# A change to a kernel

A Trainium2 kernel in Tile for eight cores. Each change is traced through the code before it is run; then its result is given, and at the end why.

## The inputs

From the reference program:

~~~python
kernel_name = 'mk_xattn_ffn_d2_seqx_r2_599342'
~~~

The reference program's inputs, by name, type and shape, before any split over the cores:

~~~text
x: bfloat16 [8, 100, 512]
ctx_1024: bfloat16 [8, 722, 512]
L0_xattn_w_q: bfloat16 [512, 512]
L0_xattn_w_k: bfloat16 [512, 512]
L0_xattn_w_v: bfloat16 [512, 512]
L0_xattn_w_o: bfloat16 [512, 512]
L0_ffn_gate_w: bfloat16 [8, 512]
L0_ffn_balance_bias: bfloat16 [8]
L0_ffn_w1: bfloat16 [8, 1024, 512]
L0_ffn_w2: bfloat16 [8, 512, 1024]
L1_xattn_Wq: bfloat16 [512, 512]
L1_xattn_bq: bfloat16 [512]
L1_xattn_Wk: bfloat16 [512, 512]
L1_xattn_bk: bfloat16 [512]
L1_xattn_Wv: bfloat16 [512, 512]
L1_xattn_bv: bfloat16 [512]
L1_xattn_Wo: bfloat16 [512, 512]
L1_xattn_bo: bfloat16 [512]
L1_ffn_Wg: bfloat16 [8, 512]
L1_ffn_ln_scale: bfloat16 [8, 512]
L1_ffn_ln_bias: bfloat16 [8, 512]
L1_ffn_W1: bfloat16 [8, 512, 128]
L1_ffn_b1: bfloat16 [8, 128]
L1_ffn_W2: bfloat16 [8, 128, 512]
L1_ffn_b2: bfloat16 [8, 512]
~~~

## The kernel

This version passes the check below. Lines that stand in the diff are not repeated here, as marked.

~~~python
from concourse import mybir, bass
from concourse.masks import make_identity
BF = mybir.dt.bfloat16
F32 = mybir.dt.float32
U32 = mybir.dt.uint32
AF = mybir.ActivationFunctionType
OP = mybir.AluOpType
AX = mybir.AxisListType
ET = mybir.EngineType
CORES = ("core_a", "core_b", "hbm")
T = 100
D = 512
NK = 722
NKP = 768
KL = NK - 640
HK = 361
NH = 16
E = 8
GROUPS = [list(range(8))]
SCALE = 1.0 / (32.0 ** 0.5)
SHIFT = 32.0
SUM_LO, SUM_HI = 1e-28, 1e34
def input_shard_spec():
    return {
        "x": (CORES, None, None),
        "ctx_1024": (CORES, None, None),
        "L0_ffn_w1": (CORES, None, None),
        "L0_ffn_w2": (CORES, None, None),
    }
def kernel(tc, ins, outs):
    nc = tc.nc
    with tc.sbuf_pool(name="sb", bufs=1) as sb, \
         tc.sbuf_pool(name="rot", bufs=2) as rot, \
         tc.psum_pool(name="ps", bufs=1) as ps, \
# ... lines 35 to 44 stand in the diff
        return t
    ctx = ins["ctx_1024"]
    CA = 368
    ctxT = sb.tile([128, 4, NKP], BF, name="ctxT")
    nc.sync.dma_start_transpose(out=ctxT[:, :, 0:CA], in_=ctx[0, 0:CA, :])
    wk0 = [load_t(ins["L0_xattn_w_k"][0:256, :], 256, "wk0a")]
    xb = sb.tile([T, D], BF, name="xb")
    nc.scalar.dma_start(out=xb[:], in_=ins["x"][0])
    ct2 = sb.tile([2, D], BF, name="ct2")
    nc.scalar.dma_start(out=ct2[:], in_=ctx[0, 720:722, :])
    nc.sync.dma_start_transpose(out=ctxT[:, :, CA:720], in_=ctx[0, CA:720, :])
    wq0 = [load_t(ins["L0_xattn_w_q"][0:256, :], 256, "wq0a")]
    wk0.append(load_t(ins["L0_xattn_w_k"][256:512, :], 256, "wk0b"))
# ... lines 58 to 67 stand in the diff
    nc.sync.dma_start(out=W1f[:], in_=ins["L1_ffn_W1"].rearrange("e (p k) h -> p e k h", k=4))
    W2f = sb.tile([128, E, D], BF, name="W2f")
    nc.sync.dma_start(out=W2f[:], in_=ins["L1_ffn_W2"].rearrange("e h d -> h e d"))
# ... lines 71 to 84 stand in the diff
    small2 = sb.tile([20, 128], BF, name="small2")
# ... lines 86 to 91 stand in the diff
    nc.gpsimd.dma_start(out=b2[:], in_=ins["L1_ffn_b2"][:, :])
    bal = sb.tile([1, E], BF, name="bal")
# ... lines 94 to 153 stand in the diff
    class Attn:
        def __init__(self, l, qT, kT, v, w, resid, bias_row, strided):
            self.l, self.qT, self.kT, self.v, self.w = l, qT, kT, v, w
            self.resid, self.bias_row, self.strided = resid, bias_row, strided
            self.oT = sb.tile([128, 4, T], BF, name="oT" + l)
            self.at = sb.tile([T, NH, 32], BF, name="at" + l)
            self.rec = sb.tile([T, NH], F32, name="rec" + l)
# ... lines 161 to 236 stand in the diff
            with tc.For_i(0, 4) as g:
                gs = bass.ds(g, 1)
                qg = rot.tile([128, T], BF, name="qg_fb", bufs=1)
                kg = rot.tile([128, NK], BF, name="kg_fb", bufs=1)
                vg = rot.tile([128, 6, 4, 33], BF, name="vg_fb", bufs=1)
                ag = rot.tile([T, 128], BF, name="ag_fb", bufs=1)
                nc.vector.tensor_copy(qg[:], self.qT[:, gs, :].rearrange("p a t -> p (a t)"))
                nc.vector.tensor_copy(kg[:], self.kT[:, gs, 0:NK].rearrange("p a t -> p (a t)"))
# ... lines 245 to 270 stand in the diff
                                         start=(i == 0), stop=(i == 5))
                    nc.vector.tensor_scalar(ag[:, rows], o[0:T, 0:32], sm[:], None, op0=OP.mult)
# ... lines 273 to 349 stand in the diff
    with tc.collective(replica_groups=GROUPS, shared_outs=[xall[:]], sems=1) as cc:
        (recv,) = cc.sems
        inc = cc.remote_dma_broadcast_einops(xall[:], xT1[:].rearrange("p k t -> p (k t)"), remote_sem=recv,
# ... lines 353 to 359 stand in the diff
    nc.vector.tensor_copy(lg0[:], p[0:T, 0:E])
    m8 = sb.tile([T, 8], F32, name="m8")
    i8 = sb.tile([T, 8], U32, name="i8")
    nc.vector.max_with_indices(m8[:], i8[:], lg0[:])
    ex = sb.tile([T, 2], F32, name="ex")
    nc.scalar.activation(ex[:], m8[:, 0:2], AF.Exp, scale=-1.0)
    i8f = sb.tile([T, 8], F32, name="i8f")
    nc.vector.tensor_copy(i8f[:], i8[:])
    sg = sb.tile([T, 2], F32, name="sg")
    nc.vector.tensor_scalar(sg[:], ex[:], 1.0, None, op0=OP.add)
    nc.vector.reciprocal(sg[:], sg[:])
    den = sb.tile([T, 1], F32, name="den")
    nc.vector.tensor_scalar(den[:], sg[:, 0:1], sg[:, 1:2], 1e-6, op0=OP.add, op1=OP.add)
    nc.vector.reciprocal(den[:], den[:])
    nc.vector.tensor_scalar(sg[:], sg[:], den[:], None, op0=OP.mult)
    c0 = sb.tile([T, E], F32, name="c0")
    c1 = sb.tile([T, E], F32, name="c1")
    nc.vector.tensor_scalar(c0[:], iota8[:], i8f[:, 0:1], sg[:, 0:1], op0=OP.is_equal, op1=OP.mult)
# ... lines 378 to 415 stand in the diff
            (recv,) = cc.sems
            inc = cc.remote_dma_broadcast_einops(yall[:].rearrange("p r k t -> p r (k t)"),
                                                 yT[:].rearrange("p r k t -> p r (k t)"), remote_sem=recv,
                                                 rearrange="R p S f -> S p R f")
            cc.wait_inc(recv, inc, acquire=[yall[:]])
    def combine(p, yall, dts):
        for s, dt in enumerate(dts):
            for e in range(E):
                nc.tensor.matmul(p[0:T, s * 128:(s + 1) * 128], lhsT=yall[:, e, s, :], rhs=ident[:],
                                 start=(e == 0), stop=(e == E - 1))
        cols = slice(dts[0] * 128, (dts[-1] + 1) * 128)
        nc.vector.tensor_tensor(x2[:, cols], p[0:T, 0:128 * len(dts)], x1[:, cols], op=OP.add)
        for dt in dts:
            nc.vector.bn_stats(st2[:, dt, :], x2[:, dt * 128:(dt + 1) * 128])
    parts = ((0, 1, 2), (3,))
    yTs = [sb.tile([128, E, len(d), T], BF, name=f"yT{i}") for i, d in enumerate(parts)]
    yalls = [sb.tile([128, E, len(d), T], BF, name=f"yall{i}") for i, d in enumerate(parts)]
    for s, dt in enumerate(parts[0]):
        y_piece(dt, yTs[0], s)
# ... lines 435 to 507 stand in the diff
    nc.vector.tensor_copy(lg1[:], p[0:T, 0:E])
    n8 = sb.tile([T, 8], F32, name="n8")
    j8 = sb.tile([T, 8], U32, name="j8")
# ... lines 511 to 541 stand in the diff
        x4 = sb.tile([T, HD], BF, name=f"x4{half}")
        nc.vector.tensor_tensor(x4[:], p[0:T, 0:HD], x3[:, cols], op=OP.add)
        oall = sb.tile([128, E, HD], BF, name=f"oall{half}")
        with tc.collective(replica_groups=GROUPS, shared_outs=[oall[0:T]], sems=1, stream=f"out{half}") as cc:
            (recv,) = cc.sems
            inc = cc.remote_dma_broadcast_einops(oall[0:T], x4[:], remote_sem=recv, repeat="R p f -> S p R f")
            cc.wait_inc(recv, inc, acquire=[oall[0:T]])
        nc.sync.dma_start(out=outs[0][:, :, cols].rearrange("r p f -> p r f"), in_=oall[0:T])
~~~

## The check

Each version is built for the chip and then run in the instruction-level simulator with its race detector on. The run must end, and the outputs must be finite and agree with the reference within bounds. A version can fail by a data race, a semaphore race, a deadlock, NaN or inf, wrong values, a read of memory that it has not written, or a refusal by the build. The simulator fills memory that was never written with NaN and refuses most reads of bytes that still belong to an earlier tile. Tile gives a tile its slot at its first write; tiles of one tag take their slots in the order in which the code first writes them, while other ready work may be reordered; a deadlock over slots is found when the kernel is built. The race detector takes semaphore waits and drains, with what follows from them, as order. Queue order serves between TensorE's matmuls and transposes, except in the row-tile case below; on another engine it does not order a compute instruction's write after an earlier compute instruction's read, whatever the distance. It also counts as data races, when nothing orders them, two engines on one PSUM bank and 32-partition quadrant, reads included; two matmuls from different row tiles of one tiling mode into one bank and quadrant; and two Pool instructions in which different Q7 cores both read or both write the same 16 partitions, the cores being counted from each operand's start partition. A wait on an engine's compute instruction covers its earlier compute instructions. Most reads of SBUF or PSUM bytes last written under another tensor's name are refused, padding included.

## Change 1, to the kernel above

~~~diff
--- before.py
+++ after.py
@@ -35,10 +35,10 @@
          tc.manual_schedule(engines={ET.PE, ET.Activation, ET.DVE, ET.Pool}):
         body(tc, nc, ins, outs, sb, rot, ps)
 def body(tc, nc, ins, outs, sb, rot, ps):
-    def big():
-        return ps.tile([128, 2, 512], F32, name="big", tag="big", bufs=3)
-    def gen(shape=(128, 512), dt=F32):
-        return ps.tile(list(shape), dt, name="gen", tag="gen", bufs=2)
+    def one(shape=(128, 512), dt=F32):
+        return ps.tile(list(shape), dt, name="one", tag="one", bufs=4)
+    def three():
+        return ps.tile([128, 3, 512], F32, name="three", tag="three", bufs=1)
     def load_t(src, rows, name):
         t = sb.tile([128, src.shape[-1] // 128, rows], BF, name=name)
         nc.sync.dma_start_transpose(out=t[:], in_=src)
@@ -58,10 +58,10 @@
     wq0.append(load_t(ins["L0_xattn_w_q"][256:512, :], 256, "wq0b"))
     wv0 = load_t(ins["L0_xattn_w_v"][:, :], 512, "wv0")
     wo0 = load_t(ins["L0_xattn_w_o"][:, :], 512, "wo0")
-    wk1 = load_t(ins["L1_xattn_Wk"][:, :], 512, "wk1")
+    wv1 = load_t(ins["L1_xattn_Wv"][:, :], 512, "wv1")
     w1T = load_t(ins["L0_ffn_w1"][0], 1024, "w1T")
     w2T = load_t(ins["L0_ffn_w2"][0], 512, "w2T")
-    wv1 = load_t(ins["L1_xattn_Wv"][:, :], 512, "wv1")
+    wk1 = load_t(ins["L1_xattn_Wk"][:, :], 512, "wk1")
     wq1 = load_t(ins["L1_xattn_Wq"][:, :], 512, "wq1")
     wo1 = load_t(ins["L1_xattn_Wo"][:, :], 512, "wo1")
     W1f = sb.tile([128, E, 4, 128], BF, name="W1f")
@@ -71,14 +71,12 @@
     nc.scalar.preload_act_table_set("natural_log_exp_and_others")
     ident = sb.tile([128, 128], BF, name="ident")
     make_identity(nc, ident[:])
-    eps = sb.tile([128, 1], F32, name="eps")
-    nc.gpsimd.memset(eps[:], 1e-5)
     ones = sb.tile([128, 512], BF, name="ones")
     nc.vector.memset(ones[:], 1.0)
     nc.vector.memset(ctxT[:, :, NK:NKP], 0.0)
-    pts = [sb.tile([128, 4, 6, 128], BF, name=f"pt{i}") for i in range(3)]
+    pts = [sb.tile([128, 12, 128], BF, name=f"pt{i}") for i in range(6)]
     for t in pts:
-        nc.vector.memset(t[:, :, :, T:128], 0.0)
+        nc.vector.memset(t[:, :, T:128], 0.0)
     small = sb.tile([32, D], BF, name="small")
     for i, nm in enumerate(("L0_ffn_gate_w", "L1_ffn_Wg", "L1_ffn_ln_scale", "L1_ffn_ln_bias")):
         nc.gpsimd.dma_start(out=small[8 * i:8 * i + 8, :], in_=ins[nm][:, :])
@@ -86,6 +84,12 @@
     for i, nm in enumerate(("L1_xattn_bq", "L1_xattn_bk", "L1_xattn_bv")):
         nc.gpsimd.dma_start(out=small2[4 * i:4 * i + 4, :], in_=ins[nm][:].rearrange("(a b) -> a b", b=128))
     nc.gpsimd.dma_start(out=small2[12:20, :], in_=ins["L1_ffn_b1"][:, :])
+    k0, k1 = [sb.tile([128, 4, NKP], BF, name=n) for n in ("k0", "k1")]
+    v0, v1 = [sb.tile([128, 6, NH, 33], BF, name=n) for n in ("v0", "v1")]
+    for k in (k0, k1):
+        nc.gpsimd.memset(k[:, :, NK:NKP], 0.0)
+    for v in (v0, v1):
+        nc.gpsimd.memset(v[:, :, :, 32:33], 1.0)
     bo_row = sb.tile([1, D], BF, name="bo_row")
     nc.gpsimd.dma_start(out=bo_row[:], in_=ins["L1_xattn_bo"][:].rearrange("(a b) -> a b", a=1))
     b2 = sb.tile([8, D], BF, name="b2")
@@ -94,60 +98,64 @@
     nc.gpsimd.dma_start(out=bal[:], in_=ins["L0_ffn_balance_bias"][:].rearrange("(a b) -> a b", a=1))
     iota8 = sb.tile([T, E], F32, name="iota8")
     nc.gpsimd.iota(iota8[:], pattern=[[1, E]], base=0, channel_multiplier=0, allow_small_or_imprecise_dtypes=True)
-    k0, k1 = [sb.tile([128, 4, NKP], BF, name=n) for n in ("k0", "k1")]
-    v0, v1 = [sb.tile([128, 6, NH, 33], BF, name=n) for n in ("v0", "v1")]
-    for k in (k0, k1):
-        nc.gpsimd.memset(k[:, :, NK:NKP], 0.0)
-    for v in (v0, v1):
-        nc.gpsimd.memset(v[:, :, :, 32:33], 1.0)
-    def rstd_of(mv):
+    def warm(n):
+        p = one()
+        for i in range(n):
+            nc.tensor.matmul(p[:], lhsT=ones[:, 0:128], rhs=ones[:], start=True, stop=True)
+    def ln_stats(stats):
+        mv = rot.tile([T, 2], F32, name="bnmv")
+        nc.vector.bn_aggr(mv[:], stats[:].rearrange("p a b -> p (a b)"))
         lv = rot.tile([T, 1], F32, name="bnlv")
-        nc.scalar.activation(lv[:], mv[:, 1:2], AF.Ln, bias=eps[0:T, :])
+        nc.scalar.activation(lv[:], mv[:, 1:2], AF.Ln, bias=1e-5)
         rstd = rot.tile([T, 1], F32, name="rstd")
         nc.scalar.activation(rstd[:], lv[:], AF.Exp, scale=-0.5)
-        return rstd
-    def ln_apply(src, stats, xh):
-        mv = rot.tile([T, 2], F32, name="bnmv")
-        nc.vector.bn_aggr(mv[:], stats[:].rearrange("p a b -> p (a b)"))
-        rstd = rstd_of(mv)
+        return mv, rstd
+    def ln_apply(src, mv, rstd, xh):
         nc.vector.tensor_scalar(xh[:], src, mv[:, 0:1], rstd[:], op0=OP.subtract, op1=OP.mult)
     def transpose_x(xh, xT, strided=False):
-        p = gen([128, 4, T], BF)
+        p = one([128, 4, T], BF)
         for k in range(4):
             s = xh[:, bass.ds(k, 128, step=4)] if strided else xh[:, k * 128:(k + 1) * 128]
             nc.tensor.transpose(p[:, k, :], s, ident[0:T, 0:T])
         nc.vector.tensor_copy(xT[:], p[:])
-    def q_piece(q, xT, w, o, n, wo, bias):
-        p = gen([128, n, T])
+    def q_piece(q, xT, w, o, n, bias):
+        p = one([128, n, T])
         for i in range(n):
             for k in range(4):
-                nc.tensor.matmul(p[:, i, :], lhsT=w[:, k, wo + 128 * i:wo + 128 * i + 128], rhs=xT[:, k, :],
+                nc.tensor.matmul(p[:, i, :], lhsT=w[:, k, 128 * i:128 * i + 128], rhs=xT[:, k, :],
                                  start=(k == 0), stop=(k == 3))
         if bias is None:
             nc.vector.tensor_copy(q[:, o:o + n, :], p[:])
         else:
             nc.vector.tensor_tensor(q[:, o:o + n, :], p[:], bias[:, o:o + n].unsqueeze(2).to_broadcast([128, n, T]),
                                     op=OP.add)
-    def k_piece(kT, o, w, wo, bias):
-        p = big()
+    def k_mm(c, w, wo):
+        p = one()
+        for k in range(4):
+            nc.tensor.matmul(p[:, 0:HK], lhsT=w[:, k, wo:wo + 128], rhs=ctxT[:, k, HK * c:HK * c + HK],
+                             start=(k == 0), stop=(k == 3))
+        return p
+    def k_ev(kT, o, c, p, bias, eng):
+        dst = kT[:, o, HK * c:HK * c + HK]
+        if bias is None:
+            nc.vector.tensor_copy(dst, p[:, 0:HK])
+        elif eng == "act":
+            nc.scalar.activation(dst, p[:, 0:HK], AF.Identity, bias=bias[:, o:o + 1])
+        else:
+            nc.vector.tensor_scalar(dst, p[:, 0:HK], bias[:, o:o + 1], None, op0=OP.add)
+    def k_piece(kT, o, w, wo, bias, eng):
         for c in range(2):
-            for k in range(4):
-                nc.tensor.matmul(p[:, c, 0:HK], lhsT=w[:, k, wo:wo + 128],
-                                 rhs=ctxT[:, k, HK * c:HK * c + HK], start=(k == 0), stop=(k == 3))
-        dst = kT[:, o, 0:NK].rearrange("p (c t) -> p c t", c=2)
-        if bias is None:
-            nc.vector.tensor_copy(dst, p[:, :, 0:HK])
-        else:
-            nc.scalar.activation(dst, p[:, :, 0:HK], AF.Identity, bias=bias[:, o:o + 1])
-    def v_piece(v, i, w, act):
-        p = big()
-        for c in range(2):
-            for k in range(4):
-                nc.tensor.matmul(p[:, c, :], lhsT=ctxT[:, k, 128 * (i + c):128 * (i + c) + 128], rhs=w[:, k, :],
-                                 start=(k == 0), stop=(k == 3))
-        dst = v[:, i:i + 2, :, 0:32]
-        src = p[:].rearrange("p c (h d) -> p c h d", d=32)
-        if act:
+            k_ev(kT, o, c, k_mm(c, w, wo), bias, eng)
+    def v_mm(i, w):
+        p = one()
+        for k in range(4):
+            nc.tensor.matmul(p[:], lhsT=ctxT[:, k, 128 * i:128 * i + 128], rhs=w[:, k, :], start=(k == 0),
+                             stop=(k == 3))
+        return p
+    def v_ev(v, i, p, eng):
+        dst = v[:, i, :, 0:32]
+        src = p[:].rearrange("p (h d) -> p h d", d=32)
+        if eng == "act":
             nc.scalar.copy(dst, src)
         else:
             nc.vector.tensor_copy(dst, src)
@@ -161,76 +169,100 @@
             self.xo = sb.tile([T, D], F32, name="xo" + l)
             self.xh = sb.tile([T, D], BF, name="xh" + l)
             self.xT = sb.tile([128, 4, T], BF, name="xT" + l)
-            self.acc = {}
-        def scores(self, p):
+        @staticmethod
+        def block(j, i):
+            if j == 0:
+                return i
+            return 8 + i if i < 4 else 2 + i
+        def scores(self, p, split=False):
             g, jj = p // 2, 2 * (p % 2)
-            pt = pts[g % 3]
-            ps2 = [big(), big()]
-            for i in range(6):
-                for j in (jj, jj + 1):
-                    rows = slice(32 * j, 32 * j + 32)
-                    nc.tensor.matmul(ps2[j - jj][:, i // 3, (i % 3) * T:(i % 3 + 1) * T],
-                                     lhsT=self.kT[rows, g, 128 * i:128 * i + 128], rhs=self.qT[rows, g, :],
-                                     start=True, stop=True)
-            for j in (jj, jj + 1):
-                nc.scalar.activation(pt[:, j, :, 0:T].rearrange("p (c i) t -> p c i t", c=2),
-                                     ps2[j - jj][:, :, 0:3 * T].rearrange("p c (i t) -> p c i t", i=3), AF.Exp,
+            pt = pts[p % 6]
+            if split:
+                banks = [one() for _ in range(3)]
+                bank = lambda b: banks[b]
+            else:
+                t = three()
+                bank = lambda b: t[:, b, :]
+            for a, b in (((0, 0), (1, 4)), ((0, 1), (1, 5)), ((0, 2), (1, 0)), ((0, 3), (1, 1)),
+                         ((0, 4), (1, 2)), ((0, 5), (1, 3))):
+                for j, i in (a, b):
+                    rows = slice(32 * (jj + j), 32 * (jj + j) + 32)
+                    n, s = divmod(self.block(j, i), 4)
+                    nc.tensor.matmul(bank(n)[:, s * T:(s + 1) * T], lhsT=self.kT[rows, g, 128 * i:128 * i + 128],
+                                     rhs=self.qT[rows, g, :], start=True, stop=True)
+            if split:
+                for n in range(3):
+                    nc.scalar.activation(pt[:, 4 * n:4 * n + 4, 0:T],
+                                         banks[n][:, 0:4 * T].rearrange("p (s t) -> p s t", s=4), AF.Exp,
+                                         bias=-SHIFT, scale=SCALE)
+            else:
+                nc.scalar.activation(pt[:, :, 0:T].rearrange("p (n s) t -> p n s t", n=3),
+                                     t[:, :, 0:4 * T].rearrange("p n (s t) -> p n s t", s=4), AF.Exp,
                                      bias=-SHIFT, scale=SCALE)
         def values(self, p):
-            g, jj = p // 2, 2 * (p % 2)
-            half = p // 4
             if p % 4 == 0:
-                self.acc[half] = gen([128, 8, 33])
-            o = self.acc[half]
-            for j in (jj, jj + 1):
-                h = 4 * g + j
+                self.acc = ps.tile([128, 8, 33], F32, name="acc", tag="acc", bufs=1)
+            for j in range(2):
+                h = 2 * p + j
                 for i in range(6):
                     r = KL if i == 5 else 128
-                    nc.tensor.matmul(o[:, h % 8, :], lhsT=pts[g % 3][0:r, j, i, :], rhs=self.v[0:r, i, h, :],
-                                     start=(i == 0), stop=(i == 5))
+                    nc.tensor.matmul(self.acc[:, h % 8, :], lhsT=pts[p % 6][0:r, self.block(j, i), :],
+                                     rhs=self.v[0:r, i, h, :], start=(i == 0), stop=(i == 5))
         def normalize(self, half):
-            o, hs = self.acc[half], slice(8 * half, 8 * half + 8)
+            o, hs = self.acc, slice(8 * half, 8 * half + 8)
             nc.vector.reciprocal(self.rec[:, hs], o[0:T, :, 32])
             nc.vector.tensor_tensor(self.at[:, hs, :], o[0:T, :, 0:32],
                                     self.rec[:, hs].unsqueeze(2).to_broadcast([T, 8, 32]), op=OP.mult)
         def turn(self, half):
-            p = gen([128, 2, T], BF)
+            p = one([128, 2, T], BF)
             flat = self.at[:].rearrange("t h d -> t (h d)")
             for i in range(2):
                 g = 2 * half + i
                 nc.tensor.transpose(p[:, i, :], flat[:, g * 128:(g + 1) * 128], ident[0:T, 0:T])
             nc.vector.tensor_copy(self.oT[:, 2 * half:2 * half + 2, :], p[:])
-        def flag(self):
+        def count(self):
             junk = rot.tile([T, NH], F32, name="junk")
             cnt = rot.tile([T, 2], F32, name="cnt")
             nc.vector.tensor_scalar(junk[:], self.rec[:], 1.0 / SUM_HI, 0.0, op0=OP.is_lt, op1=OP.add,
                                     accum_out=cnt[:, 0:1])
             nc.vector.tensor_scalar(junk[:], self.rec[:], 1.0 / SUM_LO, 0.0, op0=OP.is_gt, op1=OP.add,
                                     accum_out=cnt[:, 1:2])
-            cb = rot.tile([T, 2], BF, name="cntb")
-            nc.vector.tensor_copy(cb[:], cnt[:])
-            p = gen()
+            self.cb = rot.tile([T, 2], BF, name="cntb")
+            nc.vector.tensor_copy(self.cb[:], cnt[:])
+        def flag(self):
+            p = one()
             for c in range(2):
-                nc.tensor.matmul(p[0:1, 0:1], lhsT=ones[0:T, 0:1], rhs=cb[:, c:c + 1], start=(c == 0), stop=(c == 1))
+                nc.tensor.matmul(p[0:1, 0:1], lhsT=ones[0:T, 0:1], rhs=self.cb[:, c:c + 1], start=(c == 0),
+                                 stop=(c == 1))
             fl = sb.tile([1, 1], mybir.dt.int32, name="flag" + self.l)
             nc.vector.tensor_copy(fl[:], p[0:1, 0:1])
             return fl
-        def o_proj(self):
-            self.stats = rot.tile([T, 2, 6], F32, name="bnst")
-            ph = [gen(), gen()]
+        def o_first(self):
+            self.ph = [one(), one()]
             for half in range(2):
                 cols = slice(256 * half, 256 * half + 256)
-                p = ph[half]
+                p = self.ph[half]
                 if self.bias_row is not None:
                     nc.tensor.matmul(p[0:T, 0:256], lhsT=ones[0:1, 0:T], rhs=self.bias_row[:, cols], start=True,
                                      stop=False)
-                for g in range(4):
+                for g in range(2):
                     nc.tensor.matmul(p[0:T, 0:256], lhsT=self.oT[:, g, :], rhs=self.w[:, g, cols],
-                                     start=(g == 0 and self.bias_row is None), stop=(g == 3))
+                                     start=(g == 0 and self.bias_row is None), stop=False)
+        def o_second(self):
+            self.stats = rot.tile([T, 2, 6], F32, name="bnst")
+            for half in range(2):
+                cols = slice(256 * half, 256 * half + 256)
+                p = self.ph[half]
+                for g in range(2, 4):
+                    nc.tensor.matmul(p[0:T, 0:256], lhsT=self.oT[:, g, :], rhs=self.w[:, g, cols],
+                                     start=False, stop=(g == 3))
                 nc.vector.tensor_tensor(self.xo[:, cols], p[0:T, 0:256], self.resid[:, cols], op=OP.add)
                 nc.vector.bn_stats(self.stats[:, half, :], self.xo[:, cols])
-        def norm(self):
-            ln_apply(self.xo[:], self.stats, self.xh)
+        def norm_a(self):
+            self.mv, self.rstd = ln_stats(self.stats)
+        def norm_b(self):
+            ln_apply(self.xo[:], self.mv, self.rstd, self.xh)
+        def norm_c(self):
             transpose_x(self.xh, self.xT, self.strided)
         def true_max(self):
             flat = self.at[:].rearrange("t h d -> t (h d)")
@@ -245,26 +277,26 @@
                 nc.vector.tensor_copy(vg[:], self.v[:, :, bass.ds(4 * g, 4), :])
                 for j in range(4):
                     rows = slice(32 * j, 32 * j + 32)
-                    p = big()
+                    p = three()
                     for c in range(2):
                         nc.tensor.matmul(p[0:T, c, 0:HK], lhsT=qg[rows, :], rhs=kg[rows, HK * c:HK * c + HK],
                                          start=True, stop=True)
                     nm = rot.tile([T, 1], F32, name="nm_fb")
-                    nc.vector.tensor_reduce(out=nm[:], in_=p[0:T, :, 0:HK], axis=AX.XY, op=OP.max, negate=True)
+                    nc.vector.tensor_reduce(out=nm[:], in_=p[0:T, 0:2, 0:HK], axis=AX.XY, op=OP.max, negate=True)
                     nc.vector.tensor_scalar(nm[:], nm[:], SCALE, None, op0=OP.mult)
                     pr = rot.tile([T, NK], BF, name="pr_fb", bufs=1)
                     sm = rot.tile([T, 1], F32, name="sm_fb")
-                    nc.scalar.activation(pr[:].rearrange("p (c t) -> p c t", c=2), p[0:T, :, 0:HK], AF.Exp,
+                    nc.scalar.activation(pr[:].rearrange("p (c t) -> p c t", c=2), p[0:T, 0:2, 0:HK], AF.Exp,
                                          bias=nm[:], scale=SCALE, accum_out=sm[:])
                     nc.vector.reciprocal(sm[:], sm[:])
-                    pT = gen([128, 6, T], BF)
+                    pT = one([128, 6, T], BF)
                     for i in range(6):
                         r = KL if i == 5 else 128
                         nc.tensor.transpose(pT[0:r, i, :], pr[:, 128 * i:128 * i + r], ident[0:T, 0:T])
                     pTs = rot.tile([128, 6, T], BF, name="pTs_fb", bufs=1)
                     nc.vector.tensor_copy(pTs[:, 0:5, :], pT[:, 0:5, :])
                     nc.vector.tensor_copy(pTs[0:KL, 5, :], pT[0:KL, 5, :])
-                    o = gen()
+                    o = one()
                     for i in range(6):
                         r = KL if i == 5 else 128
                         nc.tensor.matmul(o[0:T, 0:32], lhsT=pTs[0:r, i, :], rhs=vg[0:r, i, j, 0:32],
@@ -273,77 +305,94 @@
                 nc.vector.tensor_copy(flat[:, bass.ds(128 * g, 128)], ag[:])
             for half in range(2):
                 self.turn(half)
-            self.o_proj()
-            self.norm()
+            self.o_first()
+            self.o_second()
+            self.norm_a()
+            self.norm_b()
+            self.norm_c()
         def fallback(self, fl):
             bad = nc.values_load(fl[0:1, 0:1], min_val=0, max_val=1 << 20, skip_runtime_bounds_check_because="count")
             with tc.If(bad != 0):
                 self.true_max()
-    shift = sb.tile([128, 1], F32, name="shift")
-    nc.vector.memset(shift[:], -SHIFT)
-    warm = gen()
-    for i in range(6):
-        nc.tensor.matmul(warm[:], lhsT=ones[:, 0:128], rhs=ones[:], start=True, stop=True)
+    warm(6)
     q0 = sb.tile([128, 4, T], BF, name="q0")
     xha = sb.tile([T, D], BF, name="xha")
     xTa = sb.tile([128, 4, T], BF, name="xTa")
     sta = rot.tile([T, 2, 6], F32, name="bnst")
     for c in range(2):
         nc.vector.bn_stats(sta[:, c, :], xb[:, 256 * c:256 * c + 256])
-    ln_apply(xb[:], sta, xha)
-    p = gen([128, 4, 2], BF)
+    mva, rsa = ln_stats(sta)
+    ln_apply(xb[:], mva, rsa, xha)
+    p = one([128, 4, 2], BF)
     for k in range(4):
         nc.tensor.transpose(p[:, k, :], ct2[:, k * 128:(k + 1) * 128], ident[0:2, 0:2])
     nc.vector.tensor_copy(ctxT[:, :, 720:722], p[:])
+    pk = [k_mm(0, wk0[0], 0), k_mm(0, wk0[0], 128)]
     transpose_x(xha, xTa)
-    k_piece(k0, 0, wk0[0], 0, None)
-    q_piece(q0, xTa, wq0[0], 0, 2, 0, None)
+    k_ev(k0, 0, 0, pk[0], None, "dve")
+    k_ev(k0, 1, 0, pk[1], None, "dve")
+    k_ev(k0, 0, 1, k_mm(1, wk0[0], 0), None, "dve")
+    q_piece(q0, xTa, wq0[0], 0, 2, None)
     a0 = Attn("0", q0, k0, v0, wo0, xb, None, False)
     a0.scores(0)
-    k_piece(k0, 1, wk0[0], 128, None)
+    k_ev(k0, 1, 1, k_mm(1, wk0[0], 128), None, "dve")
+    k_piece(k0, 2, wk0[1], 0, None, "dve")
     a0.scores(1)
-    k_piece(k0, 2, wk0[1], 0, None)
-    q_piece(q0, xTa, wq0[1], 2, 2, 0, None)
+    q_piece(q0, xTa, wq0[1], 2, 2, None)
     a0.scores(2)
-    v_piece(v0, 0, wv0, False)
+    k_piece(k0, 3, wk0[1], 128, None, "dve")
     a0.scores(3)
-    v_piece(v0, 2, wv0, False)
+    for i in (0, 1):
+        v_ev(v0, i, v_mm(i, wv0), "dve")
     a0.scores(4)
-    v_piece(v0, 4, wv0, False)
+    for i in (2, 3):
+        v_ev(v0, i, v_mm(i, wv0), "dve")
     a0.scores(5)
-    k_piece(k0, 3, wk0[1], 128, None)
+    for i in (4, 5):
+        v_ev(v0, i, v_mm(i, wv0), "dve")
     a0.values(0)
+    a0.scores(6)
     a0.values(1)
-    a0.scores(6)
     a0.values(2)
+    a0.scores(7)
     a0.values(3)
     a0.normalize(0)
-    a0.scores(7)
+    p = one([128, 4, 32], BF)
+    for k in range(4):
+        nc.tensor.transpose(p[:, k, :], small[:, k * 128:(k + 1) * 128], ident[0:32, 0:32])
+    smT = sb.tile([128, 4, 32], BF, name="smT")
+    nc.scalar.copy(smT[:], p[:])
+    p = one([128, 4, 32], BF)
+    for k in range(4):
+        nc.tensor.transpose(p[:, k, :], small[:, bass.ds(k, 128, step=4)], ident[0:32, 0:32])
+    smTs = sb.tile([128, 4, 32], BF, name="smTs")
+    nc.scalar.copy(smTs[:], p[:])
+    p = one([128, 32], BF)
+    nc.tensor.transpose(p[:, 0:20], small2[:], ident[0:20, 0:20])
+    s2T = sb.tile([128, 20], F32, name="s2T")
+    nc.scalar.copy(s2T[:], p[:, 0:20])
+    bvT = sb.tile([128, 4], BF, name="bvT")
+    nc.scalar.copy(bvT[:], p[:, 8:12])
     a0.values(4)
     a0.turn(0)
     a0.values(5)
     a0.values(6)
     a0.values(7)
     a0.normalize(1)
-    p = gen([128, 4, 32], BF)
-    for k in range(4):
-        nc.tensor.transpose(p[:, k, :], small[:, k * 128:(k + 1) * 128], ident[0:32, 0:32])
-    smT = sb.tile([128, 4, 32], BF, name="smT")
-    nc.scalar.copy(smT[:], p[:])
-    p = gen([128, 32], BF)
-    nc.tensor.transpose(p[:, 0:20], small2[:], ident[0:20, 0:20])
-    s2T = sb.tile([128, 20], F32, name="s2T")
-    nc.scalar.copy(s2T[:], p[:, 0:20])
-    bvT = sb.tile([128, 4], BF, name="bvT")
-    nc.scalar.copy(bvT[:], p[:, 8:12])
-    kb = s2T[:, 4:8]
-    k_piece(k1, 0, wk1, 0, kb)
+    a0.o_first()
+    v_ev(v1, 0, v_mm(0, wv1), "act")
     a0.turn(1)
-    a0.o_proj()
-    k_piece(k1, 1, wk1, 128, kb)
+    pv = v_mm(1, wv1)
+    a0.o_second()
+    v_ev(v1, 1, pv, "act")
+    pv = [v_mm(2, wv1), v_mm(3, wv1)]
+    a0.norm_a()
+    a0.count()
+    a0.norm_b()
     fl0 = a0.flag()
-    k_piece(k1, 2, wk1, 256, kb)
-    a0.norm()
+    v_ev(v1, 2, pv[0], "act")
+    v_ev(v1, 3, pv[1], "act")
+    a0.norm_c()
     a0.fallback(fl0)
     x1, xT1 = a0.xo, a0.xT
     xall = sb.tile([128, E, 4 * T], BF, name="xall")
@@ -353,7 +402,7 @@
                                              repeat="R p f -> S p R f")
         cc.wait_inc(recv, inc, acquire=[xall[:]])
     lg0 = sb.tile([T, E], F32, name="lg0")
-    p = gen()
+    p = one()
     for k in range(4):
         nc.tensor.matmul(p[0:T, 0:E], lhsT=xT1[:, k, :], rhs=smT[:, k, 0:8], start=(k == 0), stop=False)
     nc.tensor.matmul(p[0:T, 0:E], lhsT=ones[0:1, 0:T], rhs=bal[:], start=False, stop=True)
@@ -378,38 +427,48 @@
     nc.vector.tensor_scalar(c1[:], iota8[:], i8f[:, 1:2], sg[:, 1:2], op0=OP.is_equal, op1=OP.mult)
     combb = sb.tile([T, E], BF, name="combb")
     nc.vector.tensor_tensor(combb[:], c0[:], c1[:], op=OP.add)
-    k_piece(k1, 3, wk1, 384, kb)
-    p = big()
-    for e in range(E):
-        nc.tensor.matmul(p[:, e // 4, (e % 4) * T:(e % 4 + 1) * T], lhsT=combb[:, e:e + 1].to_broadcast([T, 128]),
-                         rhs=ident[0:T, 0:T], start=True, stop=True)
+    for i in (4, 5):
+        v_ev(v1, i, v_mm(i, wv1), "act")
+    def spread(src, dst_of):
+        for c in range(2):
+            p = one()
+            for e in range(4 * c, 4 * c + 4):
+                nc.tensor.matmul(p[:, (e % 4) * T:(e % 4 + 1) * T], lhsT=src[:, e:e + 1].to_broadcast([T, 128]),
+                                 rhs=ident[0:T, 0:T], start=True, stop=True)
+            dst_of(c, p[:, 0:4 * T].rearrange("p (e t) -> p e t", t=T))
     cb = sb.tile([128, E, T], BF, name="cb")
-    nc.vector.tensor_copy(cb[:].rearrange("p (c e) t -> p c (e t)", c=2), p[:, :, 0:400])
+    spread(combb, lambda c, p: nc.vector.tensor_copy(cb[:, 4 * c:4 * c + 4, :], p))
     cball = sb.tile([128, E, T], BF, name="cball")
     with tc.collective(replica_groups=GROUPS, shared_outs=[cball[:]], sems=1) as cc:
         (recv,) = cc.sems
         inc = cc.remote_dma_broadcast_einops(cball[:], cb[:], remote_sem=recv, rearrange="R p S t -> S p R t")
         cc.wait_inc(recv, inc, acquire=[cball[:]])
+    W1s = sb.tile([128, E, 4, 128], BF, name="W1s")
+    lnsb = sb.tile([128, E, 4], BF, name="lnsb")
+    nc.gpsimd.tensor_copy(lnsb[:], smTs[:, :, 16:24].rearrange("p k e -> p e k"))
+    for e in range(E):
+        nc.gpsimd.tensor_tensor(W1s[:, e], W1f[:, e], lnsb[:, e, :].unsqueeze(2).to_broadcast([128, 4, 128]),
+                                op=OP.mult)
     xav = xall[:].rearrange("p r (k t) -> p r k t", k=4)
     hT = sb.tile([128, 8, 800], BF, name="hT")
     for m in range(8):
-        p = big()
         for c in range(2):
+            p = one()
             for k in range(4):
-                nc.tensor.matmul(p[:, c, 0:400], lhsT=w1T[:, k, m * 128:(m + 1) * 128],
+                nc.tensor.matmul(p[:, 0:400], lhsT=w1T[:, k, m * 128:(m + 1) * 128],
                                  rhs=xav[:, 4 * c:4 * c + 4, k, :], start=(k == 0), stop=(k == 3))
-        nc.scalar.activation(hT[:, m, :].rearrange("p (c t) -> p c t", c=2), p[:, :, 0:400], AF.Silu)
+            nc.scalar.activation(hT[:, m, 400 * c:400 * c + 400], p[:, 0:400], AF.Silu)
     nc.scalar.preload_act_table_set("natural_log_exp_and_others")
     x2 = sb.tile([T, D], F32, name="x2")
     st2 = rot.tile([T, 4, 6], F32, name="bnst2")
     def y_piece(dt, yT, slot):
-        p = big()
         for c in range(2):
+            p = one()
             for m in range(8):
-                nc.tensor.matmul(p[:, c, 0:400], lhsT=w2T[:, m, dt * 128:(dt + 1) * 128],
+                nc.tensor.matmul(p[:, 0:400], lhsT=w2T[:, m, dt * 128:(dt + 1) * 128],
                                  rhs=hT[:, m, 400 * c:400 * c + 400], start=(m == 0), stop=(m == 7))
             nc.vector.tensor_tensor(yT[:, 4 * c:4 * c + 4, slot, :],
-                                    p[:, c, 0:400].rearrange("p (s t) -> p s t", t=T),
+                                    p[:, 0:400].rearrange("p (s t) -> p s t", t=T),
                                     cball[:, 4 * c:4 * c + 4, :], op=OP.mult)
     def send_back(yT, yall):
         with tc.collective(replica_groups=GROUPS, shared_outs=[yall[:]], sems=1) as cc:
@@ -435,73 +494,70 @@
     send_back(yTs[0], yalls[0])
     y_piece(3, yTs[1], 0)
     send_back(yTs[1], yalls[1])
-    p = gen([128, 4, 32], BF)
-    for k in range(4):
-        nc.tensor.transpose(p[:, k, :], small[:, bass.ds(k, 128, step=4)], ident[0:32, 0:32])
-    smTs = sb.tile([128, 4, 32], BF, name="smTs")
-    nc.scalar.copy(smTs[:], p[:])
-    W1s = sb.tile([128, E, 4, 128], BF, name="W1s")
-    lnsb = sb.tile([128, E, 4], BF, name="lnsb")
-    nc.gpsimd.tensor_copy(lnsb[:], smTs[:, :, 16:24].rearrange("p k e -> p e k"))
-    for e in range(E):
-        nc.gpsimd.tensor_tensor(W1s[:, e], W1f[:, e], lnsb[:, e, :].unsqueeze(2).to_broadcast([128, 4, 128]),
-                                op=OP.mult)
-    combine(gen(), yalls[0], parts[0])
-    v_piece(v1, 0, wv1, True)
-    combine(gen(), yalls[1], parts[1])
+    kb = s2T[:, 4:8]
+    k1_piece = lambda o, eng: k_piece(k1, o, wk1, 128 * o, kb, eng)
+    combine(one(), yalls[0], parts[0])
+    k1_piece(0, "act")
+    combine(one(), yalls[1], parts[1])
+    bo2 = sb.tile([1, D], BF, name="bo2")
+    p = one()
+    for g in range(4):
+        nc.tensor.matmul(p[0:1, :], lhsT=bvT[:, g:g + 1], rhs=wo1[:, g, :], start=(g == 0), stop=(g == 3))
     xhb = sb.tile([T, D], BF, name="xhb")
     xTb = sb.tile([128, 4, T], BF, name="xTb")
-    v_piece(v1, 2, wv1, True)
-    ln_apply(x2[:], st2, xhb)
-    transpose_x(xhb, xTb)
-    q1 = sb.tile([128, 4, T], BF, name="q1")
-    q_piece(q1, xTb, wq1, 0, 4, 0, s2T[:, 0:4])
-    bo2 = sb.tile([1, D], BF, name="bo2")
-    a1 = Attn("1", q1, k1, v1, wo1, x2, bo2, True)
-    v_piece(v1, 4, wv1, True)
-    a1.scores(0)
-    p = gen()
-    for g in range(4):
-        nc.tensor.matmul(p[0:1, :], lhsT=bvT[:, g:g + 1], rhs=wo1[:, g, :], start=(g == 0), stop=(g == 3))
-    nc.vector.tensor_tensor(bo2[:], p[0:1, :], bo_row[:], op=OP.add)
-    a1.scores(1)
-    p = gen()
+    mvb, rsb = ln_stats(st2)
+    ln_apply(x2[:], mvb, rsb, xhb)
+    ph = one()
     for e in range(E):
         for k in range(4):
-            nc.tensor.matmul(p[:, e:e + 1], lhsT=W1f[:, e, k, :], rhs=smTs[:, k, 24 + e:25 + e], start=(k == 0),
+            nc.tensor.matmul(ph[:, e:e + 1], lhsT=W1f[:, e, k, :], rhs=smTs[:, k, 24 + e:25 + e], start=(k == 0),
                              stop=(k == 3))
+    transpose_x(xhb, xTb)
     hbT = sb.tile([128, E], BF, name="hbT")
-    nc.vector.tensor_tensor(hbT[:], p[:, 0:E], s2T[:, 12:20], op=OP.add)
+    nc.vector.tensor_tensor(hbT[:], ph[:, 0:E], s2T[:, 12:20], op=OP.add)
+    nc.vector.tensor_tensor(bo2[:], p[0:1, :], bo_row[:], op=OP.add)
+    q1 = sb.tile([128, 4, T], BF, name="q1")
+    q_piece(q1, xTb, wq1, 0, 4, s2T[:, 0:4])
+    a1 = Attn("1", q1, k1, v1, wo1, x2, bo2, True)
+    a1.scores(0)
+    a1.scores(1, True)
+    k1_piece(1, "dve")
+    a1.scores(2)
     a1.values(0)
-    a1.scores(2)
+    a1.scores(3, True)
+    k1_piece(2, "dve")
     a1.values(1)
-    a1.scores(3)
+    a1.scores(4)
     a1.values(2)
-    a1.scores(4)
-    p = gen([128, 128], BF)
+    a1.scores(5, True)
+    k1_piece(3, "dve")
+    a1.values(3)
+    a1.normalize(0)
+    a1.scores(6)
+    a1.values(4)
+    a1.turn(0)
+    a1.scores(7, True)
+    p = one([128, 128], BF)
     nc.tensor.transpose(p[0:E, :], hbT[:], ident[:])
     hb = sb.tile([E, 128], BF, name="hb")
     nc.vector.tensor_copy(hb[:], p[0:E, :])
     oneh = sb.tile([E, E, T], BF, name="oneh")
     nc.vector.tensor_copy(oneh[:], ident[0:E, 0:E].unsqueeze(2).to_broadcast([E, E, T]))
-    a1.values(3)
-    a1.normalize(0)
-    a1.scores(5)
-    a1.values(4)
-    a1.turn(0)
-    a1.scores(6)
     a1.values(5)
-    a1.scores(7)
+    a1.o_first()
     a1.values(6)
     a1.values(7)
     a1.normalize(1)
     a1.turn(1)
-    a1.o_proj()
+    a1.o_second()
+    a1.norm_a()
+    a1.count()
+    a1.norm_b()
     fl1 = a1.flag()
-    a1.norm()
+    a1.norm_c()
     a1.fallback(fl1)
     x3, xT3 = a1.xo, a1.xT
-    p = gen()
+    p = one()
     for k in range(4):
         nc.tensor.matmul(p[0:T, 0:E], lhsT=xT3[:, k, :], rhs=smTs[:, k, 8:16], start=(k == 0), stop=(k == 3))
     lg1 = sb.tile([T, E], F32, name="lg1")
@@ -511,31 +567,31 @@
     nc.vector.max_with_indices(n8[:], j8[:], lg1[:])
     sel = sb.tile([T, E], BF, name="sel")
     nc.vector.tensor_scalar(sel[:], iota8[:], j8[:, 0:1], None, op0=OP.is_equal)
-    ph = big()
     gl = sb.tile([128, E, T], BF, name="gl")
-    for c in range(2):
+    gm = sb.tile([128, E, T], BF, name="gm")
+    def hidden(c):
+        p = one()
         for e in range(4 * c, 4 * c + 4):
-            dst = ph[:, c, (e % 4) * T:(e % 4 + 1) * T]
+            dst = p[:, (e % 4) * T:(e % 4 + 1) * T]
             nc.tensor.matmul(dst, lhsT=hb[:], rhs=oneh[:, e, :], start=True, stop=False)
             for k in range(4):
                 nc.tensor.matmul(dst, lhsT=W1s[:, e, k, :], rhs=xT3[:, k, :], start=False, stop=(k == 3))
-        nc.scalar.activation(gl[:, 4 * c:4 * c + 4, :].rearrange("p e t -> p (e t)"), ph[:, c, 0:400], AF.Gelu)
-    pm = big()
-    for e in range(E):
-        nc.tensor.matmul(pm[:, e // 4, (e % 4) * T:(e % 4 + 1) * T], lhsT=sel[:, e:e + 1].to_broadcast([T, 128]),
-                         rhs=ident[0:T, 0:T], start=True, stop=True)
-    pst = gen([128, T], BF)
+        nc.scalar.activation(gl[:, 4 * c:4 * c + 4, :].rearrange("p e t -> p (e t)"), p[:, 0:400], AF.Gelu)
+    hidden(0)
+    pst = one([128, T], BF)
     nc.tensor.transpose(pst[0:E, :], sel[:], ident[0:T, 0:T])
     selT = sb.tile([E, T], BF, name="selT")
     nc.vector.tensor_copy(selT[:], pst[0:E, :])
-    gm = sb.tile([128, E, T], BF, name="gm")
+    pms = []
+    spread(sel, lambda c, p: pms.append(p))
+    hidden(1)
     for c in range(2):
-        nc.vector.tensor_tensor(gm[:, 4 * c:4 * c + 4, :].rearrange("p e t -> p (e t)"), pm[:, c, 0:400],
-                                gl[:, 4 * c:4 * c + 4, :].rearrange("p e t -> p (e t)"), op=OP.mult)
+        cs = slice(4 * c, 4 * c + 4)
+        nc.vector.tensor_tensor(gm[:, cs, :], pms[c], gl[:, cs, :], op=OP.mult)
     HD = D // 2
     for half in range(2):
         cols = slice(half * HD, (half + 1) * HD)
-        p = gen()
+        p = one()
         nc.tensor.matmul(p[0:T, 0:HD], lhsT=selT[:], rhs=b2[:, cols], start=True, stop=False)
         for e in range(E):
             nc.tensor.matmul(p[0:T, 0:HD], lhsT=gm[:, e, :], rhs=W2f[:, e, cols], start=False, stop=(e == E - 1))
~~~

### Trace

1. Hunks in order.
 - `big` (2 banks, bufs 3) and `gen` (1 bank, bufs 2) become `one` (1 bank, bufs 4) and `three` (3 banks, bufs 1); `acc` (bufs 1) is added in `values`.
 - The `wk1` and `wv1` loads swap places; `eps` and `shift` go; `pts` becomes six [128, 12, 128] tiles; the memsets of `k0`, `k1`, `v0`, `v1` move up.
 - `k_mm`, `k_ev`, `v_mm`, `v_ev` split helpers into matmul and evacuation.
 - `Attn`: `block`, `scores(p, split)`, `values`, `o_first`/`o_second`, `norm_a/b/c`, `count`/`flag`.
 - `true_max` uses `three`/`one`; the main sequence is reordered; `smTs` and `W1s` move earlier; the router, FFN and tail use `one` and `spread`.

2. PSUM space: 4 x 1 + 3 + 1 = 8 banks, exactly the 8 of 2 KiB. The largest `one` tile is [128,512] F32 = 2048 B; [128,6,100] BF is 1200 B; `acc` is 8·33·4 = 1056 B. It fits.

3. `pts`: old 3·4·6·128·2 = 18432 B per partition, new 6·12·128·2 = 18432 B. No growth.

4. Slot deadlock over `one`? Run the worst stretches. In a0, `o_first` holds two; `v_mm(0, wv1)` takes a third; `turn(1)` a fourth; `pv = v_mm(1, wv1)` can reuse the slot that the ACT `v_ev(v1, 0, ...)` frees, and that copy depends on nothing later. At the tail `hidden(0)`, `pst` and two `pms` make four, and `hidden(1)` needs a free one, such as the first, freed by `AF.Gelu` of `hidden(0)`. Around `bo2`: `p`, `ph`, `transpose_x`, then `q_piece`; DVE frees `ph` and `p` before q_piece's own evacuation. No cycle in these.

5. Slot of `acc`: `values(0)` makes it, `normalize(0)` reads it after `values(3)`, and `values(4)` makes the next one afterwards, in both layers. It closes with `if p % 4 == 0` and the call order.

6. `pts[p % 6]`: `scores(6)` rewrites pts[0] after `values(0)`; `scores(7)` rewrites pts[1] after `values(1)`. In a0, `a0.values(0)`, `a0.scores(6)`, `a0.values(1)`, `a0.values(2)`, `a0.scores(7)` keep that. Padding columns T:128 are zeroed by `nc.vector.memset(t[:, :, T:128], 0.0)`, so the 128-wide `lhsT` reads written bytes.

7. Keys before scores: a0 `scores(0)` needs k0 group 0, both halves; they are evacuated just before it. Group 1 is complete before `scores(2)`, group 2 before `scores(4)`, group 3 before `scores(6)`. In a1, `k1_piece(1)`, `(2)`, `(3)` precede `scores(2)`, `(4)`, `(6)`. No unwritten read.

8. Block layout in `scores`. `block(0, i) = i`: 0..5. `block(1, i)`: i<4 gives 8..11; i=4,5 give 6,7. `divmod(.., 4)`: head 0 has i 0–3 in bank 0 and i 4,5 in bank 1 slots 0,1. Head 1 has i 4,5 in bank 1 slots 2,3 and i 0–3 in bank 2. All 12 blocks are distinct and `values` uses the same map, so the numbers are consistent.

9. Which array rows do those matmuls use? `rows = slice(32 * (jj + j), 32 * (jj + j) + 32)`. For p=0: head 0 takes partitions 0–31, head 1 takes 32–63. K = 32, M = 128: two different row tiles of one tiling mode, each writing all four quadrants.

10. Does one bank get both row tiles? Issue order: (0,0) (1,4) (0,1) (1,5) (0,2) (1,0) (0,3) (1,1) (0,4) (1,2) (0,5) (1,3). Bank 1 gets (1,4) at place 1 and (1,5) at place 3 from row tile 32; (0,4) at place 8 and (0,5) at place 10 from row tile 0. So yes. The removed code used `ps2[j - jj]`, a separate tile per head, so no bank saw two row tiles.

11. Is there an order between (1,5) and (0,4)? Between them stand (0,2), (1,0), (0,3), (1,1), all 32-row matmuls of the same two tiles. No full-array matmul or drain is among them. The Trainium skill states that different row tiles may not access one PSUM bank at the same time, that the ISA does not stop it and software must synchronise. The check accepts queue order on TensorE except across row tiles, so the distance of five issues gives no order.

12. Does Tile insert a wait? The two write disjoint columns: slots 2,3 against 0,1. Even for a same-bank pair, the generated order between two TensorE instructions is queue order alone. With `three()`, the slot wait falls at the tile's first write, place 0. With split, `banks[2]` is first written at (1,0), which may wait on an ACT or DVE evacuation of an earlier tile; that does not follow completion of (1,5). Nothing orders the pair.

13. Every call repeats it: p=3 has rows 64–95 and 96–127, bank 1 again shared; p=7 the same. It is met first in `a0.scores(0)`.

14. Remaining places. `o_first` mixes K=1 and K=128 into one bank only in layer 1; those are different tiling modes, and they accumulate as in the removed `o_proj`. `AF.Ln, bias=1e-5` is an immediate where a tile stood; the unchanged line `bias=-SHIFT, scale=SCALE` already passes a float. `gm` reads one PSUM and one SBUF operand. `true_max` slices `p[0:T, 0:2, 0:HK]`, written in both halves. `smTs` is made before `lnsb` and `ph` read it.

15. Weighing: build, slots and values show no fault. The shared middle bank is certain on every schedule, since the twelve matmuls stand in one PE queue with no wait on completion. The forecast is a data race: matmuls of two row tiles into bank 1 of the score tile, first in `a0.scores(0)`. The remaining doubt is whether the spacing is credited as order.

Verdict before the run: it fails with a data race (chance of passing: 12 in 100).

### Result

The version failed with a data race.

~~~text
concourse.bass_interp.WorkerRaceCondition: Worker process crashed during simulation: 1 (exit code 1), 2 (exit code 1), 3 (exit code 1), 4 (exit code 1), 5 (exit code 1), 6 (exit code 1), 7 (exit code 1), 8 (exit code 1)
Worker 1 raised bass_rust.PsumBankConflict: PSUM bank conflict (core 0): PE WRITE(three_253) and the earlier PE WRITE(three_253) both use PSUM bank 5, partitions 0-31, and nothing orders them: the earlier instruction is PE instruction #76 and engine PE is only synchronized with PE instructions through #68. PSUM collision: two Tensor Engine matmuls from different row tiles (stationary operands at SBUF partitions 32 and 0, tiling mode 32x128) write the same PSUM bank quadrant (partitions 0-127 and 0-127) without ordering. The PE array runs different row tiles of one tiling mode concurrently; on  [cut]
Prior Instruction I-257 :  PE Matmult out=[dt.float32@three_253_set+812:[[1536, 128], [1, 100]]] in=[dt.bfloat16@q0_194_set+12800:[[400, 32], [1, 100]], dt.bfloat16@k0_171_set+98944:[[3072, 32], [1, 128]]] start_tensor_calc=True stop_tensor_calc=True tile_size=(32, 128) tile_position=(32, 0) ldweights=False  layer=timed_kernel
Current Instruction I-262 :  PE Matmult out=[dt.float32@three_253_set+512:[[1536, 128], [1, 100]]] in=[dt.bfloat16@q0_194_set:[[400, 32], [1, 100]], dt.bfloat16@k0_171_set+512:[[3072, 32], [1, 128]]] start_tensor_calc=True stop_tensor_calc=True tile_size=(32, 128) tile_position=(0, 0) ldweights=False  layer=timed_kernel
Prior Instruction Traceback:
File "kernel.py", line 36, in kernel
body(tc, nc, ins, outs, sb, rot, ps)
File "kernel.py", line 337, in body
a0.scores(0)
File "kernel.py", line 191, in scores
nc.tensor.matmul(bank(n)[:, s * T:(s + 1) * T], lhsT=self.kT[rows, g, 128 * i:128 * i + 128],
~~~

## Trying a fix

Steps 10 to 12 found it. I-257, at offset 812 = 512 + 3·100, is `(1, 5)` from partition 32; I-262, at 512, is `(0, 4)` from partition 0. One repair is a completion wait between them: a DVE copy reading the first result and writing the second's bytes.

~~~diff
--- before.py
+++ after.py
@@ -191,4 +191,6 @@
                     nc.tensor.matmul(bank(n)[:, s * T:(s + 1) * T], lhsT=self.kT[rows, g, 128 * i:128 * i + 128],
                                      rhs=self.qT[rows, g, :], start=True, stop=True)
+                    if (j, i) == (1, 5):
+                        nc.vector.tensor_copy(bank(1)[:, 0:1], bank(1)[:, 4 * T - 1:4 * T])
             if split:
                 for n in range(3):
~~~

The copy reads the last column of `(1, 5)` and writes column 0, which `(0, 4)` overwrites with `start=True`. Both dependencies overlap in bytes, so TensorE waits for DVE, which waited for row tile 32. Banks 0 and 2 each see one row tile, and both forms of `scores` are covered. No tile or bank is added, and the copy depends only on earlier code, so no slot cycle arises. A hidden fault elsewhere remains the main risk. Chance of passing: 77 in 100.

The patched version passed the check.

The run confirms that the DVE copy orders head 1's row tile before head 0's in the middle bank, in the shared and the split form of `scores`; the patched version was not run on a chip. The patch cures the fault and keeps the three-bank layout. A completion wait is one repair and not the only one: keeping the two row tiles in separate banks, as `ps2[j - jj]` did, also removes the pair. It gives up free running of the TensorE queue before `(0, 4)`, which now follows the DVE copy, and adds one copy per call. The printed code shows no other place to mend.

## Why change 1 failed

The deciding rule is in the stated check: TensorE queue order does not serve across row tiles of one tiling mode on one bank and quadrant. The Trainium skill's PSUM page likewise leaves this synchronisation to software. Before the change, `ps2[j - jj]` gave each head a tile of its own.

On a chip such a collision is real: the skill reports error 1004 at four or more fp32 columns, and these write 100. Whether writes five places apart overlap in time was not run.

The trace in hindsight. Steps 9 to 12 decided it, and they hold. The traceback confirms the last sentence of step 13, that the fault is met first in `a0.scores(0)`; the run stopped there, so the later calls rest on the code.

The result settles step 15's doubt "whether the spacing is credited as order": five places gave none. Step 14's acceptance of `bias=1e-5` rested on analogy with `bias=-SHIFT`; the patched version leaves that line alone and passes, so it builds and runs. Step 4's slot count was made for four `one` slots. The patched version keeps those four, with `three` and `acc` beside them, and it built, so no slot cycle was found.

To carry over. When a change packs score blocks of several heads into fewer PSUM banks, list for every bank the SBUF start partition of each matmul's operands. Writes from two row tiles of one tiling mode into one bank and quadrant need a completion wait or an explicit drain between them, however many matmuls of that mode are issued in between.
